# A change to a kernel

A Trainium2 kernel in raw Bass. Each change is traced through the code before it is run; then its result is given, and at the end why.

## The inputs

The reference program's inputs, by name, type and shape:

~~~text
r_bottom_output: float32 [512, 128]
ids: int32 [512, 26]
tbl_0: float32 [1000, 128]
tbl_1: float32 [125000, 128]
tbl_2: float32 [1250, 128]
tbl_3: float32 [1250, 128]
tbl_4: float32 [1250, 128]
tbl_5: float32 [1250, 128]
tbl_6: float32 [1000, 128]
tbl_7: float32 [1250, 128]
tbl_8: float32 [1250, 128]
tbl_9: float32 [1250, 128]
tbl_10: float32 [12500, 128]
tbl_11: float32 [1000, 128]
tbl_12: float32 [12500, 128]
tbl_13: float32 [1250, 128]
tbl_14: float32 [1000, 128]
tbl_15: float32 [1250, 128]
tbl_16: float32 [1000, 128]
tbl_17: float32 [12500, 128]
tbl_18: float32 [1000, 128]
tbl_19: float32 [1250, 128]
tbl_20: float32 [1000, 128]
tbl_21: float32 [12500, 128]
tbl_22: float32 [12500, 128]
tbl_23: float32 [1250, 128]
tbl_24: float32 [1000, 128]
tbl_25: float32 [12500, 128]
W_top1: float32 [479, 512]
b_top1: float32 [512]
W_top2: float32 [512, 256]
b_top2: float32 [256]
W_top3: float32 [256, 1]
~~~

## The kernel

This version passes the check below.

~~~python
from contextlib import ExitStack
import concourse.bass as bass
from concourse import mybir
F32 = mybir.dt.float32
F32R = mybir.dt.float32r
I32 = mybir.dt.int32
ALU = mybir.AluOpType
ACT = mybir.ActivationFunctionType
ROWS = [1000, 125000, 1250, 1250, 1250, 1250, 1000, 1250, 1250, 1250, 12500, 1000, 12500,
        1250, 1000, 1250, 1000, 12500, 1000, 1250, 1000, 12500, 12500, 1250, 1000, 12500]
TABLES = len(ROWS)
P = 128
Q = 32
NQ = P // Q
BATCH = 512
BLOCKS = BATCH // P
D = 128
FEATS = TABLES + 1
ONEHOT = [f for f in range(TABLES) if ROWS[f] == min(ROWS)][:8]
GATHERED = [f for f in range(TABLES) if f not in ONEHOT]
VCH = 8
VROWS = min(ROWS) // VCH
ORDER = [0] + [1 + f for f in ONEHOT] + [1 + f for f in GATHERED]
DENSE = 1 + len(ONEHOT)
ACT_CODES = 1
TPT = 4
WIDE = len(GATHERED) % TPT
TILES = len(GATHERED) // TPT
SPAN = P // TPT // NQ
SPANS = Q // SPAN
GATHERS = WIDE + SPANS * TILES
PART = {"a": range(0, TILES // 2), "b": range(TILES // 2, TILES)}
KPAIR = (FEATS - 1) // 2
PAIRS = FEATS * KPAIR
KS = [(1, 6), (6, 10), (10, 14)]
ZCH = 3
ZROWS = PAIRS // ZCH
H1, H2 = 512, 256
N1, N2 = H1 // P, H2 // P
BANK = 512
GPB = SPAN // 2
def pair_rows():
    rows = []
    for k in range(1, KPAIR + 1):
        for f in range(FEATS):
            a, b = sorted((ORDER[f], ORDER[(f + k) % FEATS]))
            rows.append(a * FEATS - a * (a + 1) // 2 + b - a - 1)
    return rows
def build(nc, ids_gather, row_base, ids_onehot, bottom, table_rows, onehot_tables, w1_pairs, w1_bottom, b1,
          w2, b2, w3, out):
    with ExitStack() as ctx:
        def sb(name, shape, dt=F32):
            return ctx.enter_context(nc.sbuf_tensor(name, shape, dt))
        def psum(name, shape):
            return ctx.enter_context(nc.psum_tensor(name, shape, F32))
        def sem(name):
            return ctx.enter_context(nc.semaphore(name))
        NK = len(ONEHOT)
        ids_g = sb("ids_g", [P, BLOCKS * GATHERS], I32)
        base_sb = sb("base_sb", [P, BLOCKS * GATHERS], I32)
        rows_g = sb("rows_g", [P, BLOCKS * GATHERS], I32)
        ids_o = sb("ids_o", [NK, BATCH], I32)
        bottom_sb = sb("bottom_sb", [P, BLOCKS, D])
        w1p_sb = sb("w1p_sb", [ZROWS, ZCH, H1])
        w1b_sb = sb("w1b_sb", [P, H1])
        w2_sb = sb("w2_sb", [P, N1, H2])
        w3_sb = sb("w3_sb", [P, N2])
        b1_sb = sb("b1_sb", [P, N1])
        b2_sb = sb("b2_sb", [P, N2])
        ident = sb("ident", [P, P])
        first_ids = sb("first_ids", [VROWS, BATCH], I32)
        ids_r = sb("ids_r", [NK, BATCH], F32R)
        pick = sb("pick", [NK, NK, VROWS], F32R)
        ids_all = sb("ids_all", [VROWS, NK, BATCH])
        table = sb("table", [VROWS, NK, VCH, D])
        row_i = sb("row_i", [VROWS, VCH], I32)
        row_of = sb("row_of", [VROWS, VCH])
        minus_row = sb("minus_row", [VROWS, VCH])
        distance = sb("distance", [VROWS, BATCH])
        high = [sb(f"high{i}", [VROWS, VCH, D], F32R) for i in range(2)]
        low = [sb(f"low{i}", [VROWS, VCH, D], F32R) for i in range(2)]
        onehot = [sb(f"onehot{i}", [VROWS, VCH, BATCH], F32R) for i in range(2)]
        denseT = sb("denseT", [P, DENSE, BATCH])
        emb = sb("emb", [P, GATHERS, D])
        featT = sb("featT", [P, Q, NQ, Q])
        gram = sb("gram", [P, Q, FEATS])
        gramT = sb("gramT", [P, FEATS + KPAIR, Q])
        pairs = sb("pairs", [P, PAIRS])
        pairsT = sb("pairsT", [ZROWS, ZCH, P])
        h1T = sb("h1T", [P, N1, P])
        h2T = sb("h2T", [P, N2, P])
        y_sb = sb("y_sb", [1, BATCH])
        psT = {"a": psum("psTa", [P, 4, P]), "b": psum("psTb", [P, 4, P])}
        psG = [psum(f"psG{i}", [P, 2, BANK]) for i in range(2)]
        psZ = psum("psZ", [P, 4, P])
        psM = psum("psM", [P, 4, P])
        ids_in = sem("ids_in")
        first_ids_in = sem("first_ids_in")
        onehot_ids_in = sem("onehot_ids_in")
        ids_r_ready = sem("ids_r_ready")
        pick_ready = sem("pick_ready")
        spread_done = sem("spread_done")
        spread_out = sem("spread_out")
        bottom_in = sem("bottom_in")
        weights_in = sem("weights_in")
        table_in = [sem(f"table_in{k}") for k in range(NK)]
        rows_ready = sem("rows_ready")
        ident_zero = sem("ident_zero")
        ident_ready = sem("ident_ready")
        iota_done = sem("iota_done")
        row_of_ready = sem("row_of_ready")
        pad_ready = sem("pad_ready")
        high_ready = sem("high_ready")
        low_ready = sem("low_ready")
        onehot_dve = sem("onehot_dve")
        onehot_act = sem("onehot_act")
        distance_ready = sem("distance_ready")
        lookup_done = sem("lookup_done")
        lookup_out = sem("lookup_out")
        bottomT_done = sem("bottomT_done")
        bottomT_ready = sem("bottomT_ready")
        gathered = [sem(f"gathered{k}") for k in range(GATHERS)]
        transposed = {g: sem(f"transposed_{g}") for g in PART}
        feat_in = {g: sem(f"feat_in_{g}") for g in PART}
        wide_transposed = sem("wide_transposed")
        wide_in = sem("wide_in")
        dense_in = sem("dense_in")
        gram_done = sem("gram_done")
        gram_act = sem("gram_act")
        gram_dve = sem("gram_dve")
        gramT_ready = sem("gramT_ready")
        pairs_act = sem("pairs_act")
        pairs_dve = sem("pairs_dve")
        pairsT_done = sem("pairsT_done")
        pairsT_act = sem("pairsT_act")
        pairsT_dve = sem("pairsT_dve")
        h1_done = sem("h1_done")
        h1_act = sem("h1_act")
        h1_dve = sem("h1_dve")
        h2_done = sem("h2_done")
        h2_ready = sem("h2_ready")
        y_done = sem("y_done")
        y_ready = sem("y_ready")
        out_written = sem("out_written")
        WEIGHT_DMAS = 6
        def spread_psum(k):
            return (psZ, psM)[k % 2][0:VROWS].rearrange("p a b -> p (a b)")
        def gram_block(span, j):
            return psG[span % 2][Q * j:Q * (j + 1), :, 0:GPB * NQ * FEATS].rearrange(
                "p b (i s) -> p b i s", i=GPB)[:, :, :, j * FEATS:(j + 1) * FEATS]
        def gram_to(span, j):
            return gram[Q * j:Q * (j + 1), span * SPAN:(span + 1) * SPAN, :].rearrange(
                "p (b i) g -> p b i g", b=2)
        def feat_to(span, part):
            lo = DENSE + WIDE + TPT * PART[part].start
            hi = DENSE + WIDE + TPT * PART[part].stop
            return featT[:, span * SPAN:(span + 1) * SPAN, :, lo:hi].rearrange("p i j f -> p (i j) f")
        def feat_from(part):
            return psT[part][:, 0:len(PART[part]), :].rearrange("p q (f s) -> p s (q f)", f=TPT)
        def dense_from(t, span):
            return denseT[:, :, bass.ts(t, P)].rearrange("p f (j i) -> p i j f", j=NQ)[
                :, span * SPAN:(span + 1) * SPAN]
        def band(k0, k1):
            return bass.AP(gramT, k0 * Q, [[(FEATS + KPAIR) * Q, P], [Q, k1 - k0], [Q + 1, FEATS]])
        def pairs_to(k0, k1):
            return pairs[:, (k0 - 1) * FEATS:(k1 - 1) * FEATS].rearrange("p (k f) -> p k f", f=FEATS)
        block = ctx.enter_context(nc.Block())
        @block.sync
        def _(sp):
            sp.dma_start(ids_g[:], ids_gather).then_inc(ids_in, 16)
            sp.dma_start(base_sb[:], row_base).then_inc(ids_in, 16)
            sp.dma_start(first_ids[:], ids_onehot[0:1, :].to_broadcast([VROWS, BATCH])).then_inc(first_ids_in, 16)
            sp.dma_start(ids_o[:], ids_onehot).then_inc(onehot_ids_in, 16)
            for k in range(NK):
                if k >= 2:
                    sp.wait_ge(high_ready, k - 1)
                sp.dma_start(table[:, k], onehot_tables[k].rearrange("(p c) d -> p c d", c=VCH))\
                    .then_inc(table_in[k], 16)
                if k == 1:
                    sp.dma_start(bottom_sb[:], bottom.rearrange("(t p) d -> p t d", p=P)).then_inc(bottom_in, 16)
            sp.wait_ge(high_ready, NK)
            sp.dma_start(w1b_sb[:], w1_bottom).then_inc(weights_in, 16)
            sp.dma_start(w1p_sb[:], w1_pairs.rearrange("(c p) n -> p c n", c=ZCH)).then_inc(weights_in, 16)
            sp.dma_start(w2_sb[:], w2.rearrange("(c p) n -> p c n", c=N1)).then_inc(weights_in, 16)
            sp.dma_start(b1_sb[:], b1).then_inc(weights_in, 16)
            sp.dma_start(b2_sb[:], b2).then_inc(weights_in, 16)
            sp.dma_start(w3_sb[:], w3).then_inc(weights_in, 16)
            sp.wait_ge(y_ready, BLOCKS)
            sp.dma_start(out, y_sb[:]).then_inc(out_written, 16)
            sp.wait_ge(out_written, 16)
        @block.gpsimd
        def _(pool):
            nc.gpsimd.iota(row_i[:], pattern=[[1, VCH]], base=0, channel_multiplier=VCH).then_inc(iota_done, 1)
            nc.gpsimd.memset(ident[:], 0.0).then_inc(ident_zero, 1)
            pool.wait_ge(ident_zero, 1)
            nc.gpsimd.affine_select(out=ident[:], in_=ident[:], compare_op=ALU.not_equal, fill=1.0, base=0,
                                    pattern=[[-1, P]], channel_multiplier=1).then_inc(ident_ready, 1)
            pool.wait_ge(rows_ready, 1)
            def gather(t, k):
                if t > 0:
                    pool.wait_ge(gathered[k], 16 * t)
                col = t * GATHERS + k
                nc.gpsimd.indirect_dma_start(
                    out=emb[:, k, :], out_offset=None, in_=table_rows[:],
                    in_offset=bass.IndirectOffsetOnAxis(ap=rows_g[:, col:col + 1], axis=0),
                ).then_inc(gathered[k], 16)
            for t in range(BLOCKS):
                if t > 0:
                    pool.wait_ge(wide_transposed, t)
                for k in range(WIDE):
                    gather(t, k)
                for s in range(SPANS):
                    for part in PART:
                        if t > 0:
                            pool.wait_ge(transposed[part], SPANS * (t - 1) + s + 1)
                        for q in PART[part]:
                            gather(t, WIDE + s * TILES + q)
        @block.tensor
        def _(pe):
            def lookup(k):
                if k >= 2:
                    pe.wait_ge(lookup_out, k - 1)
                pe.wait_ge(high_ready, k + 1)
                for c in range(VCH):
                    if c < VCH - ACT_CODES:
                        pe.wait_ge(onehot_dve, k * (VCH - ACT_CODES) + c + 1)
                    else:
                        pe.wait_ge(onehot_act, k * ACT_CODES + c - (VCH - ACT_CODES) + 1)
                    nc.tensor.matmul(psG[k % 2][:, 0, :], high[k % 2][:, c, :], onehot[k % 2][:, c, :],
                                     start=(c == 0), stop=False)
                pe.wait_ge(low_ready, k + 1)
                for c in range(VCH):
                    last = nc.tensor.matmul(psG[k % 2][:, 0, :], low[k % 2][:, c, :], onehot[k % 2][:, c, :],
                                            start=False, stop=(c == VCH - 1))
                last.then_inc(lookup_done, 1)
            def transposes(t, s, first=False):
                for part in PART:
                    if not first:
                        pe.wait_ge(feat_in[part], SPANS * t + s)
                    if part == "a" and (s == 1 or s == 0 and first):
                        pe.wait_ge(wide_in, t + 1)
                    for n, q in enumerate(PART[part]):
                        k = WIDE + s * TILES + q
                        pe.wait_ge(gathered[k], 16 * t + 16)
                        last = nc.tensor.transpose(psT[part][:, n, :], emb[:, k, :], ident[:])
                    last.then_inc(transposed[part], 1)
            def wide_transposes(t):
                if isinstance(t, int) and t == 0:
                    pe.wait_ge(bottomT_ready, 1)
                else:
                    pe.wait_ge(feat_in["a"], SPANS * t + 1)
                for k in range(WIDE):
                    pe.wait_ge(gathered[k], 16 * t + 16)
                    last = nc.tensor.transpose(psT["a"][:, k, :], emb[:, k, :], ident[:])
                last.then_inc(wide_transposed, 1)
            def gram_products(t, s):
                for part in PART:
                    pe.wait_ge(feat_in[part], SPANS * t + s + 1)
                pe.wait_ge(wide_in, t + 1)
                pe.wait_ge(dense_in, SPANS * t + s + 1)
                for n in range(SPAN):
                    i = s * SPAN + n
                    col = n % GPB * NQ * FEATS
                    last = nc.tensor.matmul(
                        psG[s % 2][:, n // GPB, col:col + NQ * FEATS],
                        featT[:, i, :, :], featT[:, i, :, 0:FEATS], start=True, stop=True)
                last.then_inc(gram_done, 1)
            def taken_out(spans):
                pe.wait_ge(gram_act, spans)
                pe.wait_ge(gram_dve, spans)
            def pair_transposes(b):
                for c in range(ZCH):
                    if c == 0:
                        pe.wait_ge(pairs_dve, 2 * b + 1)
                    elif c == 1:
                        pe.wait_ge(pairs_act, b + 1)
                    else:
                        pe.wait_ge(pairs_dve, 2 * b + 2)
                    dst = psM[0:ZROWS, 0, :] if c == 2 else psZ[0:ZROWS, c, :]
                    last = nc.tensor.transpose(dst, pairs[:, c * ZROWS:(c + 1) * ZROWS], ident[:])
                    if c > 0:
                        last.then_inc(pairsT_done, 1)
            def layer1_bottom(b, n):
                nc.tensor.matmul(psG[n // 2][:, n % 2, 0:P], w1b_sb[:, n * P:(n + 1) * P],
                                 denseT[:, 0, bass.ts(b, P)], start=True, stop=False)
            def layer1_pairs(b):
                pe.wait_ge(pairsT_dve, b + 1)
                pe.wait_ge(pairsT_act, b + 1)
                for n in range(N1):
                    for c in range(ZCH):
                        last = nc.tensor.matmul(psG[n // 2][:, n % 2, 0:P], w1p_sb[:, c, n * P:(n + 1) * P],
                                                pairsT[:, c, :], start=False, stop=(c == ZCH - 1))
                    last.then_inc(h1_done, 1)
            def layer2(b):
                for c in range(N1):
                    if c % 2 == 0:
                        pe.wait_ge(h1_act, 2 * b + c // 2 + 1)
                    else:
                        pe.wait_ge(h1_dve, 2 * b + c // 2 + 1)
                    for m in range(N2):
                        last = nc.tensor.matmul((psM if m == 0 else psZ)[:, 0, :], w2_sb[:, c, m * P:(m + 1) * P],
                                                h1T[:, c, :], start=(c == 0), stop=(c == N1 - 1))
                        if c == N1 - 1:
                            last.then_inc(h2_done, 1)
            def layer3(b):
                pe.wait_ge(h2_ready, b + 1)
                for c in range(N2):
                    last = nc.tensor.matmul(psM[0:1, 1, :], w3_sb[:, c:c + 1], h2T[:, c, :],
                                            start=(c == 0), stop=(c == N2 - 1))
                last.then_inc(y_done, 1)
            pe.wait_ge(ids_r_ready, 1)
            pe.wait_ge(pick_ready, 1)
            for k in range(1, NK):
                if k >= 3:
                    pe.wait_ge(spread_out, k - 2)
                nc.tensor.matmul(spread_psum(k), pick[:, k, :], ids_r[:], start=True, stop=True)\
                    .then_inc(spread_done, 1)
            for k in range(NK):
                lookup(k)
                if k == 0:
                    pe.wait_ge(bottom_in, 16)
                    pe.wait_ge(ident_ready, 1)
                    for b in range(BLOCKS):
                        last = nc.tensor.transpose(psT["b"][:, b, :], bottom_sb[:, b, :], ident[:])
                    last.then_inc(bottomT_done, 1)
                elif k == 1:
                    wide_transposes(0)
                    transposes(0, 0, first=True)
                elif k <= SPANS:
                    transposes(0, k - 1)
            pe.wait_ge(pad_ready, 1)
            pe.wait_ge(lookup_out, NK)
            gram_products(0, 0)
            gram_products(0, 1)
            taken_out(1)
            gram_products(0, 2)
            transposes(1, 0)
            taken_out(2)
            gram_products(0, 3)
            wide_transposes(1)
            transposes(1, 1)
            pe.wait_ge(weights_in, 16 * WEIGHT_DMAS)
            def block_steps(t, last):
                taken_out(SPANS * t - 1)
                gram_products(t, 0)
                pair_transposes(t - 1)
                taken_out(SPANS * t)
                gram_products(t, 1)
                transposes(t, 2)
                taken_out(SPANS * t + 2)
                for n in range(N1):
                    layer1_bottom(t - 1, n)
                layer1_pairs(t - 1)
                pe.wait_ge(h1_act, 2 * t - 1)
                pe.wait_ge(h1_dve, 2 * t - 1)
                gram_products(t, 2)
                transposes(t, 3)
                if not last:
                    transposes(t + 1, 0)
                pe.wait_ge(h1_act, 2 * t)
                pe.wait_ge(h1_dve, 2 * t)
                gram_products(t, 3)
                if not last:
                    wide_transposes(t + 1)
                layer2(t - 1)
                if not last:
                    transposes(t + 1, 1)
                layer3(t - 1)
            with nc.tensor.Fori(1, BLOCKS - 1) as t:
                block_steps(t, False)
            block_steps(BLOCKS - 1, True)
            last_block = BLOCKS - 1
            taken_out(SPANS * BLOCKS - 1)
            layer1_bottom(last_block, 0)
            layer1_bottom(last_block, 1)
            taken_out(SPANS * BLOCKS)
            layer1_bottom(last_block, 2)
            layer1_bottom(last_block, 3)
            pair_transposes(last_block)
            layer1_pairs(last_block)
            layer2(last_block)
            layer3(last_block)
        @block.scalar
        def _(act):
            def split_high(k):
                if k >= 2:
                    act.wait_ge(lookup_done, k - 1)
                act.wait_ge(table_in[k], 16)
                nc.scalar.activation(high[k % 2][:], table[:, k], ACT.Copy).then_inc(high_ready, 1)
            def lookup_to_sbuf(k):
                act.wait_ge(lookup_done, k + 1)
                nc.scalar.activation(denseT[:, 1 + k, :], psG[k % 2][:, 0, :], ACT.Copy).then_inc(lookup_out, 1)
            def encode(k):
                act.wait_ge(row_of_ready, 2)
                if k == 0:
                    act.wait_ge(first_ids_in, 16)
                else:
                    act.wait_ge(spread_out, k)
                source = first_ids[:] if k == 0 else ids_all[:, k, :]
                for n in range(ACT_CODES):
                    c = VCH - ACT_CODES + n
                    if k + n > 0:
                        act.wait_ge(onehot_act, k * ACT_CODES + n)
                    nc.scalar.activation(distance[:], source, ACT.Abs, bias=minus_row[:, c:c + 1])\
                        .then_inc(distance_ready, 1)
                    act.wait_ge(distance_ready, k * ACT_CODES + n + 1)
                    nc.scalar.activation(onehot[k % 2][:, c, :], distance[:], ACT.Relu, scale=-1.0, bias=1.0)\
                        .then_inc(onehot_act, 1)
            def fill_wide(t):
                act.wait_ge(wide_transposed, t + 1)
                nc.scalar.activation(
                    featT[:, :, :, DENSE:DENSE + WIDE].rearrange("p i j f -> p (i j) f"),
                    psT["a"][:, 0:WIDE, :].rearrange("p f s -> p s f"), ACT.Copy).then_inc(wide_in, 1)
            def fill_dense(t, s):
                nc.scalar.activation(featT[:, s * SPAN:(s + 1) * SPAN, :, 0:DENSE], dense_from(t, s), ACT.Copy)\
                    .then_inc(dense_in, 1)
            def fill_gathered(t, s, part):
                act.wait_ge(transposed[part], SPANS * t + s + 1)
                nc.scalar.activation(feat_to(s, part), feat_from(part), ACT.Copy).then_inc(feat_in[part], 1)
            def take_gram(t, s):
                act.wait_ge(gram_done, SPANS * t + s + 1)
                nc.scalar.activation(gram_to(s, 0), gram_block(s, 0), ACT.Copy)
                nc.scalar.activation(gram_to(s, 1), gram_block(s, 1), ACT.Copy).then_inc(gram_act, 1)
            def pick_pairs(b):
                act.wait_ge(gramT_ready, b + 1)
                nc.scalar.activation(pairs_to(*KS[1]), band(*KS[1]), ACT.Copy).then_inc(pairs_act, 1)
            def pairsT_to_sbuf(b):
                act.wait_ge(pairsT_done, 2 * b + 2)
                nc.scalar.activation(pairsT[:, 2, :], psM[0:ZROWS, 0, :], ACT.Copy).then_inc(pairsT_act, 1)
            def relu1(b):
                for n in range(0, N1, 2):
                    act.wait_ge(h1_done, N1 * b + n + 1)
                    nc.scalar.activation(h1T[:, n, :], psG[n // 2][:, n % 2, 0:P], ACT.Relu,
                                         bias=b1_sb[:, n:n + 1]).then_inc(h1_act, 1)
            def relu2(b):
                for m in range(N2):
                    act.wait_ge(h2_done, N2 * b + m + 1)
                    last = nc.scalar.activation(h2T[:, m, :], (psM if m == 0 else psZ)[:, 0, :], ACT.Relu,
                                                bias=b2_sb[:, m:m + 1])
                last.then_inc(h2_ready, 1)
            def y_to_sbuf(b):
                act.wait_ge(y_done, b + 1)
                nc.scalar.activation(y_sb[:, bass.ts(b, P)], psM[0:1, 1, :], ACT.Copy).then_inc(y_ready, 1)
            def spread_to_sbuf(k):
                act.wait_ge(spread_done, k)
                nc.scalar.activation(ids_all[:, k, :], spread_psum(k), ACT.Copy).then_inc(spread_out, 1)
            act.wait_ge(ident_ready, 1)
            nc.scalar.activation(pick[:], ident[0:NK, 0:NK].unsqueeze(2).to_broadcast([NK, NK, VROWS]), ACT.Copy)\
                .then_inc(pick_ready, 1)
            for k in range(1, 3):
                spread_to_sbuf(k)
            split_high(0)
            encode(0)
            for k in range(3, 5):
                spread_to_sbuf(k)
            split_high(1)
            encode(1)
            for k in range(5, NK):
                spread_to_sbuf(k)
            for k in range(NK):
                lookup_to_sbuf(k)
                if k + 2 < NK:
                    split_high(k + 2)
                    encode(k + 2)
                if k == 0:
                    act.wait_ge(bottomT_done, 1)
                    nc.scalar.activation(denseT[:, 0, :], psT["b"][:].rearrange("p b s -> p (b s)"), ACT.Copy)\
                        .then_inc(bottomT_ready, 1)
                elif k <= SPANS:
                    if k == 1:
                        fill_wide(0)
                    fill_gathered(0, k - 1, "a")
                    fill_gathered(0, k - 1, "b")
            act.wait_ge(lookup_out, NK)
            for s in range(SPANS):
                fill_dense(0, s)
            take_gram(0, 0)
            take_gram(0, 1)
            take_gram(0, 2)
            fill_dense(1, 0)
            fill_gathered(1, 0, "b")
            take_gram(0, 3)
            fill_wide(1)
            fill_dense(1, 1)
            fill_gathered(1, 1, "b")
            pick_pairs(0)
            act.wait_ge(weights_in, 16 * WEIGHT_DMAS)
            def block_steps(t, last):
                take_gram(t, 0)
                pairsT_to_sbuf(t - 1)
                take_gram(t, 1)
                fill_dense(t, 2)
                fill_gathered(t, 2, "b")
                relu1(t - 1)
                take_gram(t, 2)
                fill_dense(t, 3)
                fill_gathered(t, 3, "b")
                if not last:
                    fill_dense(t + 1, 0)
                    fill_gathered(t + 1, 0, "b")
                take_gram(t, 3)
                if not last:
                    fill_wide(t + 1)
                relu2(t - 1)
                if not last:
                    fill_dense(t + 1, 1)
                    fill_gathered(t + 1, 1, "b")
                y_to_sbuf(t - 1)
                pick_pairs(t)
            with nc.scalar.Fori(1, BLOCKS - 1) as t:
                block_steps(t, False)
            block_steps(BLOCKS - 1, True)
            last_block = BLOCKS - 1
            pairsT_to_sbuf(last_block)
            relu1(last_block)
            relu2(last_block)
            y_to_sbuf(last_block)
        @block.vector
        def _(dve):
            def encode(k):
                if k == 0:
                    dve.wait_ge(first_ids_in, 16)
                else:
                    dve.wait_ge(spread_out, k)
                if k >= 2:
                    dve.wait_ge(lookup_done, k - 1)
                source = first_ids[:] if k == 0 else ids_all[:, k, :]
                for c in range(VCH - ACT_CODES):
                    nc.vector.tensor_scalar(onehot[k % 2][:, c, :], source, row_of[:, c:c + 1], None,
                                            ALU.is_equal).then_inc(onehot_dve, 1)
            def split_low(k):
                dve.wait_ge(high_ready, k + 1)
                dve.wait_ge(table_in[k], 16)
                nc.vector.tensor_tensor(low[k % 2][:], table[:, k], high[k % 2][:].bitcast(F32), ALU.subtract)\
                    .then_inc(low_ready, 1)
            def fill_gathered(t, s, part):
                dve.wait_ge(transposed[part], SPANS * t + s + 1)
                nc.vector.tensor_copy(feat_to(s, part), feat_from(part)).then_inc(feat_in[part], 1)
            def take_gram(t, s):
                dve.wait_ge(gram_done, SPANS * t + s + 1)
                nc.vector.tensor_copy(gram_to(s, 2), gram_block(s, 2))
                nc.vector.tensor_copy(gram_to(s, 3), gram_block(s, 3)).then_inc(gram_dve, 1)
            def transpose_gram(b):
                dve.wait_ge(gram_act, SPANS * b + SPANS)
                dve.wait_ge(gram_dve, SPANS * b + SPANS)
                nc.vector.transpose(gramT[:, 0:FEATS, :], gram[:].rearrange("p i g -> p g i"))
                nc.vector.transpose(gramT[:, FEATS:, :], gram[:, :, 0:KPAIR].rearrange("p i g -> p g i"))\
                    .then_inc(gramT_ready, 1)
            def pick_pairs(b):
                dve.wait_ge(gramT_ready, b + 1)
                nc.vector.tensor_copy(pairs_to(*KS[0]), band(*KS[0])).then_inc(pairs_dve, 1)
                nc.vector.tensor_copy(pairs_to(*KS[2]), band(*KS[2])).then_inc(pairs_dve, 1)
            def pairsT_to_sbuf(b):
                dve.wait_ge(pairsT_done, 2 * b + 1)
                nc.vector.tensor_copy(pairsT[:, 0:2, :], psZ[0:ZROWS, 0:2, :]).then_inc(pairsT_dve, 1)
            def relu1(b):
                for n in range(1, N1, 2):
                    dve.wait_ge(h1_done, N1 * b + n + 1)
                    nc.vector.tensor_scalar(h1T[:, n, :], psG[n // 2][:, n % 2, 0:P], b1_sb[:, n:n + 1], 0.0,
                                            ALU.add, ALU.max).then_inc(h1_dve, 1)
            dve.wait_ge(iota_done, 1)
            nc.vector.tensor_copy(row_of[:], row_i[:]).then_inc(row_of_ready, 1)
            nc.vector.tensor_scalar(minus_row[:], row_i[:], -1.0, None, ALU.mult).then_inc(row_of_ready, 1)
            dve.wait_ge(row_of_ready, 2)
            dve.wait_ge(ids_in, 32)
            nc.vector.tensor_tensor(rows_g[:], ids_g[:], base_sb[:], ALU.add).then_inc(rows_ready, 1)
            dve.wait_ge(onehot_ids_in, 16)
            nc.vector.tensor_copy(ids_r[:], ids_o[:]).then_inc(ids_r_ready, 1)
            for k in range(NK):
                encode(k)
                split_low(k)
                if k == 0:
                    nc.vector.memset(featT[:, :, :, FEATS:Q], 0.0).then_inc(pad_ready, 1)
            take_gram(0, 0)
            take_gram(0, 1)
            take_gram(0, 2)
            fill_gathered(1, 0, "a")
            take_gram(0, 3)
            transpose_gram(0)
            pick_pairs(0)
            fill_gathered(1, 1, "a")
            dve.wait_ge(weights_in, 16 * WEIGHT_DMAS)
            def block_steps(t, last):
                take_gram(t, 0)
                pairsT_to_sbuf(t - 1)
                take_gram(t, 1)
                fill_gathered(t, 2, "a")
                relu1(t - 1)
                take_gram(t, 2)
                fill_gathered(t, 3, "a")
                if not last:
                    fill_gathered(t + 1, 0, "a")
                take_gram(t, 3)
                transpose_gram(t)
                pick_pairs(t)
                if not last:
                    fill_gathered(t + 1, 1, "a")
            with nc.vector.Fori(1, BLOCKS - 1) as t:
                block_steps(t, False)
            block_steps(BLOCKS - 1, True)
            last_block = BLOCKS - 1
            pairsT_to_sbuf(last_block)
            relu1(last_block)
def kernel(**inputs):
    import numpy as _np
    import concourse.bacc as _bacc
    from concourse import mybir as _mybir
    from concourse.bass_utils import run_bass_kernel_spmd as _run
    x = {name: _np.ascontiguousarray(a) for name, a in inputs.items()}
    ids, w1 = x["ids"], x["W_top1"]
    wide = ids[:, GATHERED[:WIDE]].reshape(BLOCKS, NQ, Q, WIDE).transpose(2, 1, 0, 3).reshape(P, BLOCKS, WIDE)
    tiles = ids[:, GATHERED[WIDE:]].reshape(BLOCKS, NQ, SPANS, SPAN, TILES, TPT).transpose(5, 3, 1, 0, 2, 4)
    starts = _np.cumsum([0] + [ROWS[f] for f in GATHERED])[:-1].astype(ids.dtype)
    wide_base = _np.broadcast_to(starts[:WIDE], wide.shape)
    tile_base = _np.broadcast_to(starts[WIDE:].reshape(TILES, TPT).T[:, None, None, None, None, :], tiles.shape)
    ids_gather, row_base = (_np.concatenate([w, n.reshape(P, BLOCKS, SPANS * TILES)], axis=2)
                            for w, n in ((wide, tiles), (wide_base, tile_base)))
    laid = {
        "ids_gather": ids_gather.reshape(P, -1),
        "row_base": row_base.reshape(P, -1),
        "ids_onehot": ids[:, ONEHOT].T,
        "bottom": x["r_bottom_output"],
        "table_rows": _np.concatenate([x[f"tbl_{f}"] for f in GATHERED]),
        "w1_pairs": w1[_np.array(pair_rows())],
        "w1_bottom": w1[PAIRS:],
        "b1": x["b_top1"].reshape(N1, P).T,
        "w2": x["W_top2"],
        "b2": x["b_top2"].reshape(N2, P).T,
        "w3": x["W_top3"].reshape(N2, P).T,
    }
    for f in ONEHOT:
        laid[f"table_{f}"] = x[f"tbl_{f}"]
    laid = {name: _np.ascontiguousarray(a) for name, a in laid.items()}
    nc = _bacc.Bacc("TRN2", target_bir_lowering=False, num_devices=1)
    aps = {name: nc.dram_tensor(name, a.shape, _mybir.dt.from_np(a.dtype), kind="ExternalInput").ap()
           for name, a in laid.items()}
    out = nc.dram_tensor("y", (1, BATCH), _mybir.dt.float32, kind="ExternalOutput").ap()
    build(nc, aps["ids_gather"], aps["row_base"], aps["ids_onehot"], aps["bottom"], aps["table_rows"],
          [aps[f"table_{f}"] for f in ONEHOT], aps["w1_pairs"], aps["w1_bottom"], aps["b1"], aps["w2"],
          aps["b2"], aps["w3"], out)
    r = _run(nc, [laid], core_ids=[0])
    return r.results[0]["y"].reshape(BATCH, 1)
~~~

## The check

Each version is built for the chip and then run in the instruction-level simulator with its race detector on. The run must end, and the outputs must be finite and agree with the reference within bounds. A version can fail by a data race, a semaphore race, a deadlock, NaN or inf, wrong values, a read of memory that it has not written, or a refusal by the build. The simulator fills memory that was never written with NaN and refuses most reads of bytes that still belong to an earlier tile. The race detector takes semaphore waits and drains, with what follows from them, as order. Queue order serves between TensorE's matmuls and transposes, except in the row-tile case below; on another engine it does not order a compute instruction's write after an earlier compute instruction's read, whatever the distance. It also counts as data races, when nothing orders them, two engines on one PSUM bank and 32-partition quadrant, reads included; two matmuls from different row tiles of one tiling mode into one bank and quadrant; and two Pool instructions in which different Q7 cores both read or both write the same 16 partitions, the cores being counted from each operand's start partition. A wait on an engine's compute instruction covers its earlier compute instructions. Most reads of SBUF or PSUM bytes last written under another tensor's name are refused, padding included.

## Change 1, to the kernel above

~~~diff
--- before.py
+++ after.py
@@ -21,10 +21,10 @@
 VCH = 8
 VROWS = min(ROWS) // VCH
 ORDER = [0] + [1 + f for f in ONEHOT] + [1 + f for f in GATHERED]
-DENSE = 1 + len(ONEHOT)
 ACT_CODES = 1
 TPT = 4
 WIDE = len(GATHERED) % TPT
+DENSE = 1 + len(ONEHOT) + WIDE
 TILES = len(GATHERED) // TPT
 SPAN = P // TPT // NQ
 SPANS = Q // SPAN
@@ -56,6 +56,7 @@
         def sem(name):
             return ctx.enter_context(nc.semaphore(name))
         NK = len(ONEHOT)
+        SPREAD_BANKS = 4
         ids_g = sb("ids_g", [P, BLOCKS * GATHERS], I32)
         base_sb = sb("base_sb", [P, BLOCKS * GATHERS], I32)
         rows_g = sb("rows_g", [P, BLOCKS * GATHERS], I32)
@@ -144,7 +145,8 @@
         out_written = sem("out_written")
         WEIGHT_DMAS = 6
         def spread_psum(k):
-            return (psZ, psM)[k % 2][0:VROWS].rearrange("p a b -> p (a b)")
+            return (psZ[0:VROWS].rearrange("p a b -> p (a b)"), psM[0:VROWS].rearrange("p a b -> p (a b)"),
+                    psG[0][0:VROWS, 1, :], psG[1][0:VROWS, 1, :])[k % SPREAD_BANKS]
         def gram_block(span, j):
             return psG[span % 2][Q * j:Q * (j + 1), :, 0:GPB * NQ * FEATS].rearrange(
                 "p b (i s) -> p b i s", i=GPB)[:, :, :, j * FEATS:(j + 1) * FEATS]
@@ -152,8 +154,8 @@
             return gram[Q * j:Q * (j + 1), span * SPAN:(span + 1) * SPAN, :].rearrange(
                 "p (b i) g -> p b i g", b=2)
         def feat_to(span, part):
-            lo = DENSE + WIDE + TPT * PART[part].start
-            hi = DENSE + WIDE + TPT * PART[part].stop
+            lo = DENSE + TPT * PART[part].start
+            hi = DENSE + TPT * PART[part].stop
             return featT[:, span * SPAN:(span + 1) * SPAN, :, lo:hi].rearrange("p i j f -> p (i j) f")
         def feat_from(part):
             return psT[part][:, 0:len(PART[part]), :].rearrange("p q (f s) -> p s (q f)", f=TPT)
@@ -205,7 +207,7 @@
                     in_offset=bass.IndirectOffsetOnAxis(ap=rows_g[:, col:col + 1], axis=0),
                 ).then_inc(gathered[k], 16)
             for t in range(BLOCKS):
-                if t > 0:
+                if t > 0 and WIDE:
                     pool.wait_ge(wide_transposed, t)
                 for k in range(WIDE):
                     gather(t, k)
@@ -237,17 +239,17 @@
                 for part in PART:
                     if not first:
                         pe.wait_ge(feat_in[part], SPANS * t + s)
-                    if part == "a" and (s == 1 or s == 0 and first):
+                    if part == "a" and s == (0 if first else 1) and WIDE:
                         pe.wait_ge(wide_in, t + 1)
                     for n, q in enumerate(PART[part]):
                         k = WIDE + s * TILES + q
                         pe.wait_ge(gathered[k], 16 * t + 16)
                         last = nc.tensor.transpose(psT[part][:, n, :], emb[:, k, :], ident[:])
                     last.then_inc(transposed[part], 1)
-            def wide_transposes(t):
-                if isinstance(t, int) and t == 0:
-                    pe.wait_ge(bottomT_ready, 1)
-                else:
+            def wide_transposes(t, first=False):
+                if not WIDE:
+                    return
+                if not first:
                     pe.wait_ge(feat_in["a"], SPANS * t + 1)
                 for k in range(WIDE):
                     pe.wait_ge(gathered[k], 16 * t + 16)
@@ -256,7 +258,6 @@
             def gram_products(t, s):
                 for part in PART:
                     pe.wait_ge(feat_in[part], SPANS * t + s + 1)
-                pe.wait_ge(wide_in, t + 1)
                 pe.wait_ge(dense_in, SPANS * t + s + 1)
                 for n in range(SPAN):
                     i = s * SPAN + n
@@ -283,10 +284,10 @@
             def layer1_bottom(b, n):
                 nc.tensor.matmul(psG[n // 2][:, n % 2, 0:P], w1b_sb[:, n * P:(n + 1) * P],
                                  denseT[:, 0, bass.ts(b, P)], start=True, stop=False)
-            def layer1_pairs(b):
+            def layer1_pairs(b, parts):
                 pe.wait_ge(pairsT_dve, b + 1)
                 pe.wait_ge(pairsT_act, b + 1)
-                for n in range(N1):
+                for n in parts:
                     for c in range(ZCH):
                         last = nc.tensor.matmul(psG[n // 2][:, n % 2, 0:P], w1p_sb[:, c, n * P:(n + 1) * P],
                                                 pairsT[:, c, :], start=False, stop=(c == ZCH - 1))
@@ -310,21 +311,26 @@
                 last.then_inc(y_done, 1)
             pe.wait_ge(ids_r_ready, 1)
             pe.wait_ge(pick_ready, 1)
-            for k in range(1, NK):
-                if k >= 3:
-                    pe.wait_ge(spread_out, k - 2)
+            def spread(k):
+                if k > SPREAD_BANKS:
+                    pe.wait_ge(spread_out, k - SPREAD_BANKS)
                 nc.tensor.matmul(spread_psum(k), pick[:, k, :], ids_r[:], start=True, stop=True)\
                     .then_inc(spread_done, 1)
+            for k in range(1, 1 + SPREAD_BANKS):
+                spread(k)
             for k in range(NK):
                 lookup(k)
                 if k == 0:
+                    for later in range(1 + SPREAD_BANKS, NK):
+                        spread(later)
                     pe.wait_ge(bottom_in, 16)
                     pe.wait_ge(ident_ready, 1)
                     for b in range(BLOCKS):
                         last = nc.tensor.transpose(psT["b"][:, b, :], bottom_sb[:, b, :], ident[:])
                     last.then_inc(bottomT_done, 1)
                 elif k == 1:
-                    wide_transposes(0)
+                    pe.wait_ge(bottomT_ready, 1)
+                    wide_transposes(0, first=True)
                     transposes(0, 0, first=True)
                 elif k <= SPANS:
                     transposes(0, k - 1)
@@ -335,9 +341,9 @@
             taken_out(1)
             gram_products(0, 2)
             transposes(1, 0)
+            wide_transposes(1)
             taken_out(2)
             gram_products(0, 3)
-            wide_transposes(1)
             transposes(1, 1)
             pe.wait_ge(weights_in, 16 * WEIGHT_DMAS)
             def block_steps(t, last):
@@ -347,21 +353,24 @@
                 taken_out(SPANS * t)
                 gram_products(t, 1)
                 transposes(t, 2)
-                taken_out(SPANS * t + 2)
-                for n in range(N1):
-                    layer1_bottom(t - 1, n)
-                layer1_pairs(t - 1)
+                for half in range(2):
+                    taken_out(SPANS * t + 1 + half)
+                    for n in (2 * half, 2 * half + 1):
+                        layer1_bottom(t - 1, n)
+                    layer1_pairs(t - 1, (2 * half, 2 * half + 1))
+                if not last:
+                    transposes(t, 3)
                 pe.wait_ge(h1_act, 2 * t - 1)
                 pe.wait_ge(h1_dve, 2 * t - 1)
                 gram_products(t, 2)
-                transposes(t, 3)
-                if not last:
+                if last:
+                    transposes(t, 3)
+                else:
                     transposes(t + 1, 0)
+                    wide_transposes(t + 1)
                 pe.wait_ge(h1_act, 2 * t)
                 pe.wait_ge(h1_dve, 2 * t)
                 gram_products(t, 3)
-                if not last:
-                    wide_transposes(t + 1)
                 layer2(t - 1)
                 if not last:
                     transposes(t + 1, 1)
@@ -377,7 +386,7 @@
             layer1_bottom(last_block, 2)
             layer1_bottom(last_block, 3)
             pair_transposes(last_block)
-            layer1_pairs(last_block)
+            layer1_pairs(last_block, range(N1))
             layer2(last_block)
             layer3(last_block)
         @block.scalar
@@ -407,11 +416,13 @@
                     nc.scalar.activation(onehot[k % 2][:, c, :], distance[:], ACT.Relu, scale=-1.0, bias=1.0)\
                         .then_inc(onehot_act, 1)
             def fill_wide(t):
-                act.wait_ge(wide_transposed, t + 1)
-                nc.scalar.activation(
-                    featT[:, :, :, DENSE:DENSE + WIDE].rearrange("p i j f -> p (i j) f"),
-                    psT["a"][:, 0:WIDE, :].rearrange("p f s -> p s f"), ACT.Copy).then_inc(wide_in, 1)
+                if WIDE:
+                    act.wait_ge(wide_transposed, t + 1)
+                    nc.scalar.activation(denseT[:, DENSE - WIDE:, bass.ts(t, P)], psT["a"][:, 0:WIDE, :], ACT.Copy)\
+                        .then_inc(wide_in, 1)
             def fill_dense(t, s):
+                if WIDE:
+                    act.wait_ge(wide_in, t + 1)
                 nc.scalar.activation(featT[:, s * SPAN:(s + 1) * SPAN, :, 0:DENSE], dense_from(t, s), ACT.Copy)\
                     .then_inc(dense_in, 1)
             def fill_gathered(t, s, part):
@@ -447,18 +458,19 @@
             act.wait_ge(ident_ready, 1)
             nc.scalar.activation(pick[:], ident[0:NK, 0:NK].unsqueeze(2).to_broadcast([NK, NK, VROWS]), ACT.Copy)\
                 .then_inc(pick_ready, 1)
-            for k in range(1, 3):
-                spread_to_sbuf(k)
+            spread_to_sbuf(1)
+            spread_to_sbuf(2)
             split_high(0)
             encode(0)
-            for k in range(3, 5):
-                spread_to_sbuf(k)
+            spread_to_sbuf(3)
             split_high(1)
             encode(1)
-            for k in range(5, NK):
-                spread_to_sbuf(k)
+            spread_to_sbuf(4)
             for k in range(NK):
                 lookup_to_sbuf(k)
+                if k == 0:
+                    for later in range(5, NK):
+                        spread_to_sbuf(later)
                 if k + 2 < NK:
                     split_high(k + 2)
                     encode(k + 2)
@@ -477,12 +489,12 @@
             take_gram(0, 0)
             take_gram(0, 1)
             take_gram(0, 2)
+            fill_gathered(1, 0, "b")
+            fill_wide(1)
             fill_dense(1, 0)
-            fill_gathered(1, 0, "b")
             take_gram(0, 3)
-            fill_wide(1)
+            fill_gathered(1, 1, "b")
             fill_dense(1, 1)
-            fill_gathered(1, 1, "b")
             pick_pairs(0)
             act.wait_ge(weights_in, 16 * WEIGHT_DMAS)
             def block_steps(t, last):
@@ -492,21 +504,23 @@
                 fill_dense(t, 2)
                 fill_gathered(t, 2, "b")
                 relu1(t - 1)
-                take_gram(t, 2)
                 fill_dense(t, 3)
-                fill_gathered(t, 3, "b")
-                if not last:
+                if last:
+                    take_gram(t, 2)
+                    fill_gathered(t, 3, "b")
+                else:
+                    fill_gathered(t, 3, "b")
+                    take_gram(t, 2)
+                    fill_gathered(t + 1, 0, "b")
+                    fill_wide(t + 1)
                     fill_dense(t + 1, 0)
-                    fill_gathered(t + 1, 0, "b")
                 take_gram(t, 3)
-                if not last:
-                    fill_wide(t + 1)
                 relu2(t - 1)
                 if not last:
+                    fill_gathered(t + 1, 1, "b")
                     fill_dense(t + 1, 1)
-                    fill_gathered(t + 1, 1, "b")
+                pick_pairs(t)
                 y_to_sbuf(t - 1)
-                pick_pairs(t)
             with nc.scalar.Fori(1, BLOCKS - 1) as t:
                 block_steps(t, False)
             block_steps(BLOCKS - 1, True)
@@ -586,9 +600,12 @@
                 take_gram(t, 1)
                 fill_gathered(t, 2, "a")
                 relu1(t - 1)
-                take_gram(t, 2)
-                fill_gathered(t, 3, "a")
-                if not last:
+                if last:
+                    take_gram(t, 2)
+                    fill_gathered(t, 3, "a")
+                else:
+                    fill_gathered(t, 3, "a")
+                    take_gram(t, 2)
                     fill_gathered(t + 1, 0, "a")
                 take_gram(t, 3)
                 transpose_gram(t)
@@ -608,7 +625,7 @@
     from concourse.bass_utils import run_bass_kernel_spmd as _run
     x = {name: _np.ascontiguousarray(a) for name, a in inputs.items()}
     ids, w1 = x["ids"], x["W_top1"]
-    wide = ids[:, GATHERED[:WIDE]].reshape(BLOCKS, NQ, Q, WIDE).transpose(2, 1, 0, 3).reshape(P, BLOCKS, WIDE)
+    wide = ids[:, GATHERED[:WIDE]].reshape(BLOCKS, P, WIDE).transpose(1, 0, 2)
     tiles = ids[:, GATHERED[WIDE:]].reshape(BLOCKS, NQ, SPANS, SPAN, TILES, TPT).transpose(5, 3, 1, 0, 2, 4)
     starts = _np.cumsum([0] + [ROWS[f] for f in GATHERED])[:-1].astype(ids.dtype)
     wide_base = _np.broadcast_to(starts[:WIDE], wide.shape)
~~~

### Trace

**Step 1. Hunks, in order.**
- `DENSE` goes from 9 to 11 by including `WIDE`. `denseT` becomes [128, 11, 512].
- `SPREAD_BANKS = 4`. `spread_psum` now rotates over psZ, psM, psG[0] bank 1 and psG[1] bank 1.
- `feat_to` uses the new DENSE.
- Pool, `transposes` and `wide_transposes` gain WIDE guards. The `bottomT_ready` wait moves to the k == 1 branch.
- `gram_products` loses its `wide_in` wait.
- `layer1_pairs` takes parts, and layer 1 is split in halves.
- Spreads 5..7 move after `lookup(0)`.
- `wide_transposes` and `transposes(t, 3)` move in the PE stream.
- `fill_wide` writes denseT, and `fill_dense` waits on `wide_in`.
- ACT order changes: spreads, fills, `take_gram(t, 2)`, and `pick_pairs(t)` now before `y_to_sbuf(t - 1)`.
- DVE order changes around `take_gram(t, 2)`.
- The host layout of `wide` changes.

**Step 2. Constants and space.** ONEHOT has 8 entries and GATHERED 18, so WIDE = 2, TILES = 4, SPAN = 8, SPANS = 4. `feat_to` covers columns 11..27 and FEATS is 27, so every column up to 27 has a writer and the pad covers 27..32. denseT grows by 4096 bytes. Adding all SBUF tensors gives 191100 bytes per partition against about 208 KiB (212992) usable. PSUM is unchanged at 8 banks. Space holds.

**Step 3. Wide layout.** Partition p of `wide` now holds sample 128t + p. The transpose gives psT["a"][d, k, sample], copied into `denseT[:, DENSE - WIDE:, bass.ts(t, P)]`, [128, 2, 128] on both sides. `dense_from` splits the sample as (j i), as for the other dense features. Slots 9 and 10 match ORDER. Values agree.

**Step 4. Spread banks.** k = 1..7 use psM, psG0b1, psG1b1, psZ, psM, psG0b1, psG1b1. spread(5) waits spread_out 1, spread(6) waits 2, spread(7) waits 3: each is the previous user of its bank. Lookups use bank 0 of psG only. Is psG bank 1 free at `gram_products(0, 0)`? PE waits `lookup_out, NK`, which follows every spread copy in ACT's stream. That covers it.

Could the prologue stall? ACT needs spreads 1..4, all issued before lookup(0). lookup(0) needs encode(0), split_high(0) and the DVE encode/split, none of which need spread 5. After lookup_done 1, ACT takes spreads 5..7, whose matmuls PE issues directly after lookup(0). No cycle. DVE encode(2) waits spread_out 2 and lookup_done 1, both met.

**Step 5. Wide chain.** Does removing `wide_in` from `gram_products` expose featT? `fill_dense` waits `wide_in, t + 1`, so dense_in implies it, and ACT's same-engine read of denseT is guarded too. psT["a"]: wide_transposes(1) waits feat_in a ≥ 5, DVE's copy of (1, 0). transposes(1, 1) then waits wide_in 2. For block 0, `first=True` at s = 0 waits wide_in 1. The bank is never written while being read.

**Step 6. featT reuse.** ACT's `fill_dense(t, 3)` overwrites span 3 last read by gram_products(t-1, 3), and take_gram(t-1, 3) waited gram_done 4t. `fill_dense(t + 1, 0)` follows take_gram(t, 0). DVE's fills follow the corresponding take_gram as well. These are ordered by waits.

**Step 7. Loop progress, t = 1.** PE: gram(1,0), pair transposes(0), gram(1,1), transposes(1,2). Half 0 waits taken_out 5 and writes psG[0]; half 1 waits taken_out 6 and writes psG[1]. transposes(1,3) waits feat_in 7, filled before relu1 on both engines. gram(1,2) waits h1 counts 1, then transposes(2,0) waits feat_in 8, now filled before take_gram(1,2). wide_transposes(2) waits feat_in a 9; DVE gives it after take_gram(1,2), gram_done 7. gram(1,3) waits dense_in 8 and h1 counts 2. Everything has a producer reachable without PE's later work. In the last trip `transposes(t, 3)` follows gram(t, 2), and ACT and DVE match that order. No deadlock appears. relu1 keeps ACT on bank 0 and DVE on bank 1 of each psG pair.

**Step 8. The swap of `pick_pairs(t)` and `y_to_sbuf(t - 1)`.** What orders the y read against the next writer of its bank? `y_to_sbuf(b)` reads `psM[0:1, 1, :]`, quadrant 0 of the psM bank. The next PE write there is `dst = psM[0:ZROWS, 0, :] if c == 2`, in pair_transposes: different columns, same bank, quadrants 0..3.

Take ACT at the end of t = 1: pick_pairs(1) increments pairs_act to 2, then y_to_sbuf(0) waits y_done 1 and reads psM. PE at t = 2 does:
- taken_out(7): gram_act 7, from take_gram(1,2), before the y read.
- gram_products(2,0): feat_in 9 and dense_in 9, from fill_gathered(2,0) and fill_dense(2,0), both before take_gram(1,3), so also before the y read.
- pair_transposes(1): pairs_dve 3, pairs_act 2, pairs_dve 4. pairs_act 2 belongs to pick_pairs(1), now ahead of the y read. DVE never waits on ACT's y_ready or anything after it.

A wait on an engine's compute instruction covers its earlier compute instructions, not later ones. In the old order pairs_act followed the y copy and covered it; here no wait does. `y_ready` is waited only by SP.

**Step 9. Does another route close it?** PE's first wait on later ACT work is taken_out(8), still take_gram(1,3), before y, and it comes after pair_transposes anyway. `Fori` is per engine and no printed line is a barrier between trips. In the epilogue, `taken_out(16)` is take_gram(3,3), and pair_transposes(3) waits pairs_act 4, from pick_pairs(3), again ahead of y_to_sbuf(2). The same pair is open there in straight-line code. The Trainium skill's "PSUM — Partial Sum Buffer" page says a TensorE write and a ScalarE read in one bank and quadrant collide even at disjoint columns.

**Step 10. Neighbours.** relu2 still precedes pick_pairs, so psZ and psM columns 0 are covered by pairs_act. pairsT_to_sbuf on psM precedes relu1, hence layer2's write there waits through h1_act. Only the y copy lost its cover.

**Step 11. Weighing.** One fault stands: TensorE's c == 2 transpose of block 1 against ScalarE's y copy of block 0 in psM, quadrant 0, recurring with blocks 2 and 3. Nothing before it deadlocks or alters values. The forecast is a data race reported as a PSUM bank conflict, no matter how the timing falls, since the detector counts order by waits.

Verdict before the run: it fails with a data race (chance of passing: 5 in 100).

### Result

The version failed with a data race.

~~~text
PsumBankConflict: PSUM bank conflict (core 0): PE WRITE(psM) and the earlier Activation READ(psM) both use PSUM bank 7, partitions 0-31, and nothing orders them: the earlier instruction is Activation instruction #92 and engine PE is only synchronized with Activation instructions through #91.
Prior Instruction I-1376 : ACT Activation out=[dt.float32@y_sb_set:R[Activation_tmp_1374][[512, 1], [1, 128]]] in=[dt.float32@psM_set+128:[[512, 1], [1, 128]], 0, 1, 0] func=ActivationFunctionType.Copy  update:S[y_ready]++1
Current Instruction I-780 :  PE Matmult wait:S[pairs_dve]>=R[PE_tmp_777] out=[dt.float32@psM_set:[[512, 117], [1, 128]]] in=[dt.float32@ident_set:[[128, 128], [1, 128]], dt.float32@pairs_set+234:[[351, 128], [1, 117]]] start_tensor_calc=True stop_tensor_calc=True is_transpose=True tile_size=(128, 128) tile_position=(0, 0)  update:S[pairsT_done]++1
~~~

## Trying a fix

Steps 8 and 9 found it: Activation #92 is the copy in `y_to_sbuf`, reading psM+128; #91, the last one covered, is `pick_pairs`. I-780 is the c == 2 transpose, writing 117 columns' partitions of psM. It needs `y_ready` at `b`, which keeps the new ACT order.

~~~diff
--- before.py
+++ after.py
@@ -278,4 +278,5 @@
                     else:
                         pe.wait_ge(pairs_dve, 2 * b + 2)
+                        pe.wait_ge(y_ready, b)
                     dst = psM[0:ZROWS, 0, :] if c == 2 else psZ[0:ZROWS, c, :]
                     last = nc.tensor.transpose(dst, pairs[:, c * ZROWS:(c + 1) * ZROWS], ident[:])
~~~

Before block b's third transpose, `y_ready` at b means that the copy for block b - 1 has ended. Its producer, `layer3(b - 1)`, is earlier in the PE stream, so no cycle arises. For b = 0 the wait asks for zero and passes at once. Later increments follow later `layer3` calls, hence the wait. The remaining risk is a fault hidden behind the first in later trips; the other reordered reuses appear covered. Chance of passing: 90 in 100.

The patched version passed the check.

The pass confirms that waiting on `y_ready` closes the bank conflict and that the check finds no second fault behind it; the patched version was not run on a chip. It cures the fault: one line serves the loop and the epilogue, and ACT keeps the new order. The third transpose may no longer overlap the earlier y copy. Putting `y_to_sbuf(t - 1)` back before `pick_pairs(t)` should also do (not run). For "117 columns' partitions", read 117 partitions of 128 columns.

## Why change 1 failed

The check's rule on PSUM banks and quadrants decides the case. The Trainium skill's PSUM page says that such an overlap raises `PSUM_COLLISION`, even at disjoint columns, and that the reader mostly gets wrong data. Before the change the `pairs_act` wait covered the y copy. The copy is now the next ACT instruction after the `pick_pairs` PE waits for, so the copy and the transpose could collide on a chip (not run).

The trace in hindsight. Step 8 decided it, naming the exact pair and the lost `pairs_act` cover. Its claim that DVE never waits on anything after the y copy holds only up to `pairs_dve` 4, which is all that the case needs: `transpose_gram(2)` waits for `gram_act` 12, from `take_gram(2, 3)`.

Step 9 is false in "PE's first wait on later ACT work is taken_out(8)". That count comes from `take_gram(1, 3)`, before the y copy. The first wait on ACT work after `y_to_sbuf(0)` is taken_out(9), from `take_gram(2, 0)`. The conclusion stands.

Step 10 is false in "psZ and psM columns 0 are covered by pairs_act". The `c == 0` transpose writes psZ before that wait. `layer3` waiting on `h2_ready` covers the `relu2` reads.

The run reported the loop pair; the epilogue pair of step 9 was not reported separately, and the patched version orders it by the same `y_ready` wait, since `pair_transposes` serves both places.

To carry over. When two calls on one engine are swapped and a wait on the later call's semaphore also covered the earlier call's PSUM access, find what now orders that access before another engine's next access to the same bank and quadrant, even at other columns.
